# A change to a kernel

A Trainium2 kernel in raw Bass. Each change is traced through the code before it is run; then its result is given, and at the end why.

## The inputs

From the reference program:

~~~python
kernel_name = 'mk_gnn_preln_d2_gnn_r32_e559c8'
~~~

The reference program's inputs, by name, type and shape:

~~~text
x: float32 [512, 1024]
src: int32 [8192]
dst: int32 [8192]
edge_weight: float32 [8192]
L0_gnn_W_hh: float32 [2048, 1024]
L0_gnn_b_hh: float32 [1024]
L0_gnn_W_oo: float32 [2048, 1024]
L0_gnn_b_oo: float32 [1024]
L0_gnn_W_ho: float32 [2048, 1024]
L0_gnn_b_ho: float32 [1024]
L0_gnn_W_a: float32 [1024, 1]
L0_gnn_b_a: float32 [1]
L0_gnn_W_hn: float32 [2048, 1024]
L0_gnn_b_hn: float32 [1024]
L0_gnn_W_on: float32 [2048, 1024]
L0_gnn_b_on: float32 [1024]
L1_gnn_W: float32 [1024, 1024]
L1_gnn_b: float32 [1024]
~~~

## The kernel

This version passes the check below. Parts that the changes do not touch are left out, as marked.

~~~python
from contextlib import ExitStack
import concourse.bass as bass
from concourse import mybir
from concourse.alu_op_type import AluOpType as ALU
ACT = mybir.ActivationFunctionType
AX = mybir.AxisListType
F32, F32R, BF16, F16 = mybir.dt.float32, mybir.dt.float32r, mybir.dt.bfloat16, mybir.dt.float16
F8, I32 = mybir.dt.float8e4, mybir.dt.int32
P = 128
EPS = 1e-5
TINY = 1e-30
BIG = float(2 ** 20)
TILE_HH, TILE_OO = 2, 12
BLOCK_H = 1
def tile_order(T):
    first = 16
    runs = [(0, first, T - first)]
    runs.append((T - first, TILE_OO, first - TILE_OO))
    runs.append((T - TILE_OO, TILE_HH, TILE_OO - TILE_HH))
    runs.append((T - TILE_HH, 0, TILE_HH))
    return runs
class Step:
    def __init__(self, eng, sem):
        self.eng, self.sem, self.n = eng, sem, 0
    def __call__(self, ins):
        self.n += 1
        ins.then_inc(self.sem, 1)
        self.eng.wait_ge(self.sem, self.n)
def build(nc, x, src, dst, edge_w, W_hh, b_hh, W_oo, b_oo, W_ho, b_ho, W_a, b_a, W_hn, b_hn, W_on, b_on,
          W_1, b_1, out):
    N, D = x.shape
    E = src.shape[0]
    B, K, T = N // P, D // P, E // P
    H = D // 2
    CT = 8
    NC = T // CT
    CE = CT * P
    RUNS = tile_order(T)
    kind_of = lambda i: 0 if i < T - TILE_OO else (1 if i < T - TILE_HH else 2)
    kinds = [(W_ho, b_ho), (W_oo, b_oo), (W_hh, b_hh)]
    UNITS = 2 * len(kinds)
    C_TOP = K * UNITS
    C_BOT = C_TOP + 2 * K
    C_L1 = C_BOT + 2 * K
    C_END = C_L1 + K
    def chunk_rows(c):
        if c < C_TOP:
            u, k = c // K, c % K
            w, row = kinds[u // 2][0], (u % 2) * D + k * P
        elif c < C_L1:
            q, k = (c - C_TOP) // K, c % K
            w, row = (W_on, W_hn)[q % 2], (q // 2) * D + k * P
        else:
            w, row = W_1, (c - C_L1) * P
        return w[row:row + P, :]
    with ExitStack() as ctx:
        place = [(nc.sbuf_base + 31) // 32 * 32]
        size = {F32: 4, F32R: 4, I32: 4, BF16: 2, F16: 2, F8: 1}
        def sb(name, shape, dt, over=None):
            n = size[dt]
            for d in shape[1:]:
                n *= d
            at = place[0] if over is None else over
            t = nc.alloc_sbuf_tensor_at(name, shape, dt, offset=at)
            if over is None:
                place[0] += (n + 31) // 32 * 32
                assert place[0] <= nc.sbuf_usable_end, (name, place[0])
            return t, at
        def sem(name):
            return ctx.enter_context(nc.semaphore(name))
        banks = ctx.enter_context(nc.psum_tensor("banks", [P, 8 * H], F32))
        bank = [banks[:, i * H:(i + 1) * H] for i in range(8)]
        xf, _ = sb("xf", [P, B, D], F32)
        fT_hi, _ = sb("fT_hi", [P, K, N], F32R)
        fT_lo, _ = sb("fT_lo", [P, K, N], F32R)
        w_raw, _ = sb("w_raw", [P, 2, D], F32)
        w_hi, _ = sb("w_hi", [P, 4, D], F32R)
        w_lo, _ = sb("w_lo", [P, 4, D], F32R)
        member, at = sb("member", [P, B, E], BF16)
        hn_hi, _ = sb("hn_hi", [P, B, D], F32R, over=at)
        hn_lo, _ = sb("hn_lo", [P, B, D], F32R, over=at + B * D * 4)
        hf, _ = sb("hf", [P, B, D], F32, over=at + 2 * B * D * 4)
        adjwT, _ = sb("adjwT", [P, B, N], F32, over=at + 3 * B * D * 4)
        rows, at = sb("rows", [P, 4, D], F32)
        dst_rep, _ = sb("dst_rep", [P, 4, CE], I32, over=at)
        adjT_hi, _ = sb("adjT_hi", [P, B, N], F32R, over=at)
        adjT_lo, _ = sb("adjT_lo", [P, B, N], F32R, over=at + B * N * 4)
        stage, at = sb("stage", [P, 4, H], F32)
        adj, _ = sb("adj", [P, B, N], F32, over=at)
        pick_dst1, _ = sb("pick_dst1", [P, 2, 3, N], BF16, over=at)
        pick_src1, _ = sb("pick_src1", [P, 2, N], BF16, over=at + 2 * 3 * N * 2)
        wa_rep, _ = sb("wa_rep", [P, D], F32)
        bias, _ = sb("bias", [P, 2, D], F32)
        lift, at = sb("lift", [P, CE], F32)
        ids_row, _ = sb("ids_row", [T, 2, P], I32, over=at)
        ids_rowf, _ = sb("ids_rowf", [T, 3, P], F32, over=at + 2 * P * 4)
        masked, at = sb("masked", [P, CE // 2], BF16)
        e_part, _ = sb("e_part", [P, 3, T], F32, over=at)
        pair_row, _ = sb("pair_row", [1, 3, T // 2], F32, over=at)
        nibble, _ = sb("nibble", [1, T // 8, 4], F32, over=at + 3 * T // 2 * 4)
        pick_src0, _ = sb("pick_src0", [P, 2, N], BF16)
        pick_dst0, _ = sb("pick_dst0", [P, 2, 3, N], BF16)
        pick_src, pick_dst = (pick_src0, pick_src1), (pick_dst0, pick_dst1)
        ident, _ = sb("ident", [P, P], F32)
        node_no, _ = sb("node_no", [P, N], F16)
        zeros, _ = sb("zeros", [P, P], BF16)
        ids_f, _ = sb("ids_f", [P, 3, T], F32)
        ids_i, _ = sb("ids_i", [P, 2, T], I32)
        node_id, _ = sb("node_id", [P, B], F32)
        w_part, _ = sb("w_part", [P, 3, T], F32)
        tile_lo, _ = sb("tile_lo", [T, 2], F32)
        pair_word, _ = sb("pair_word", [1, T // 8], I32)
        part16, _ = sb("part16", [P, T], BF16)
        rest, _ = sb("rest", [P, T], F32)
        logit, at = sb("logit", [P, T], F32)
        ex, _ = sb("ex", [P, T], F32, over=at)
        lb, _ = sb("lb", [P, T], F32)
        lifted, _ = sb("lifted", [P, 2, 32], F32)
        liftT, _ = sb("liftT", [P, 2, 32], F32)
        me, _ = sb("me", [P, T], F32)
        ba_rep, _ = sb("ba_rep", [P, 1], F32)
        ones_f, _ = sb("ones_f", [P, 1], F32)
        ones_b, _ = sb("ones_b", [P, 1], BF16)
        nhalf, _ = sb("nhalf", [P, B], F32)
        stats, _ = sb("stats", [P, B, 2, 6], F32)
        mv, _ = sb("mv", [P, B, 2], F32)
        veps, _ = sb("veps", [P, B], F32)
        rstd, _ = sb("rstd", [P, B], F32)
        count, _ = sb("count", [P, B, NC], F32)
        cmax, _ = sb("cmax", [P, B, 2 * NC], F32)
        deg_in, _ = sb("deg_in", [P, B], F32)
        deg_out, _ = sb("deg_out", [P, B], F32)
        wsum, _ = sb("wsum", [P, B], F32)
        w_out, _ = sb("w_out", [P, B], F32)
        f_dst, _ = sb("f_dst", [P, B], F32)
        f_src, _ = sb("f_src", [P, B], F32)
        rden, _ = sb("rden", [P, B], F32)
        mx, _ = sb("mx", [P, B], F32)
        mrest, _ = sb("mrest", [P, B], F32)
        mpart, _ = sb("mpart", [P, B, 3], BF16)
        table = [[nc.dram_tensor(f"table{k}{s}", [N, D], F32, kind="Internal").ap() for s in range(2)]
                 for k in range(3)]
        h_row = nc.dram_tensor("h_row", [N, D], F32, kind="Internal").ap()
        lift_row = nc.dram_tensor("lift_row", [NC, CT, P], F32, kind="Internal").ap()
        h_out = sem("h_out"); h_back = sem("h_back")
        words_ready = sem("words_ready"); x_in = [sem(f"x_in{b}") for b in range(B)]
        ids_in = sem("ids_in"); wa_in = sem("wa_in")
        dst_in = [sem(f"dst_in{s}") for s in range(4)]
        bias_in = [sem(f"bias_in{s}") for s in range(2)]
        w_in = [sem(f"w_in{s}") for s in range(2)]
        stored = [sem(f"stored{s}") for s in range(4)]
        row_in = [sem(f"row_in{s}") for s in range(4)]
        hi_done = sem("hi_done"); lo_done = sem("lo_done"); chunk_used = sem("chunk_used")
        bank_done = sem("bank_done"); evac = sem("evac")
# ... lines 155 to 164 left out
        mpart_ready = sem("mpart_ready"); me_done = sem("me_done"); arg_ready = sem("arg_ready"); ex_ready = sem("ex_ready")
        adjT_hi_done = sem("adjT_hi_done"); adjT_lo_done = sem("adjT_lo_done")
        hn_hi_done = sem("hn_hi_done"); hn_lo_done = sem("hn_lo_done")
        z_done = sem("z_done"); x_again = sem("x_again")
        x2_step = sem("x2_step"); t_ready = sem("t_ready"); out_ready = sem("out_ready")
        out_stored = [sem(f"out_stored{s}") for s in range(4)]
        def bank_ready(eng, unit, j):
            halves = unit in (UNITS, UNITS + 1)
            seen = 7 * unit - max(0, unit - UNITS) + (((j - 2) % 8) if halves else j)
            if unit == UNITS + 2:
                seen = 7 * UNITS + 2 * 6 + j
            first_chunk = K * unit + K * max(0, unit - UNITS)
            if halves and j == 1:
                eng.wait_ge(chunk_used, first_chunk + 2 * K)
            elif j == 7:
                eng.wait_ge(chunk_used, first_chunk + K)
            else:
                eng.wait_ge(bank_done, seen + (0 if halves and j == 0 else 1))
        MIX = 40
        def pairs_after(i):
            return range(i * (T // 2) // (T - MIX), (i + 1) * (T // 2) // (T - MIX))
        block = ctx.enter_context(nc.Block())
        AB = ((0, 0), (0, 1), (1, 0))
        fT, wS, hn, adjT = (fT_hi, fT_lo), (w_hi, w_lo), (hn_hi, hn_lo), (adjT_hi, adjT_lo)
        @block.sync
        def _(sp):
            for b in range(B):
                sp.dma_start(xf[:, b, :], x[b * P:(b + 1) * P, :]).then_inc(x_in[b], 16)
            for a, arr in enumerate((src, dst, edge_w)):
                tgt = ids_row[:, a, :] if a < 2 else ids_rowf[:, a, :]
                for i0, t0, n in RUNS:
                    sp.dma_start(tgt[i0:i0 + n], arr[t0 * P:(t0 + n) * P].rearrange("(t p) -> t p", p=P)).then_inc(ids_in, 16)
            def load(c):
                if c >= 2:
                    sp.wait_ge(lo_done, c - 1)
                sp.dma_start(w_raw[:, c % 2, :], chunk_rows(c)).then_inc(w_in[c % 2], 16)
            def load_bias(n, vec):
                sp.dma_start(bias[:, n % 2, :], vec.partition_broadcast(P)).then_inc(bias_in[n % 2], 16)
            load(0)
            load(1)
            sp.dma_start(wa_rep[:, :], W_a.rearrange("d o -> (d o)").partition_broadcast(P)).then_inc(wa_in, 16)
            sp.dma_start(ba_rep[:, :], b_a.partition_broadcast(P)).then_inc(wa_in, 16)
            load_bias(0, b_ho)
            load_bias(1, b_oo)
            sp.wait_ge(h_ready, B)
            sp.dma_start(h_row.rearrange("(b p) d -> p b d", p=P), xf[:, :, :]).then_inc(h_out, 16)
            for c in range(2, K + 6):
                load(c)
            for u in range(UNITS):
                for j in range(8):
                    e = 8 * u + j
                    sp.wait_ge(evac, e + 1)
                    m, n = j // 2, j % 2
                    sp.dma_start(table[u // 2][u % 2][m * P:(m + 1) * P, n * H:(n + 1) * H],
                                 stage[:, e % 4, :]).then_inc(stored[e % 4], 16)
                if u % 2 == 1:
                    load_bias(2 + u // 2, (b_hh, b_on, b_hn)[u // 2])
                for c in range(K * (u + 1) + 6, K * (u + 2) + 6):
                    load(c)
            for c in range(C_TOP + 6 + K, C_BOT + 4):
                load(c)
            sp.wait_ge(evac, 8 * UNITS + 8)
            load_bias(5, b_1)
            sp.wait_ge(me_done, 1)
            sp.dma_start(hf[:, :, :], h_row.rearrange("(b p) d -> p b d", p=P)).then_inc(h_back, 16)
            sp.wait_ge(hn_lo_done, B)
            for c in range(C_BOT + 4, C_BOT + 6):
                load(c)
            for b in range(B):
                sp.dma_start(hf[:, b, :], x[b * P:(b + 1) * P, :]).then_inc(x_again, 16)
# ... lines 235 to 243 left out
        def _(pool):
            pool.memset(ident[:, :], 0.0).then_inc(consts2, 1)
            pool.iota(node_no[:, :], [[1, N]], base=0, channel_multiplier=0,
                      allow_small_or_imprecise_dtypes=True).then_inc(consts, 1)
            pool.iota(node_id[:, :], [[P, B]], base=0, channel_multiplier=1,
                      allow_small_or_imprecise_dtypes=True).then_inc(consts, 1)
            pool.memset(ones_f[:, :], 1.0).then_inc(consts, 1)
            pool.memset(ones_b[:, :], 1.0).then_inc(consts, 1)
# ... lines 252 to 257 left out
            def power(n, dst_t, src_t, ready, done):
                pool.wait_ge(ready, n)
                pool.tensor_tensor(dst_t[:, :], src_t[:, :], nhalf[:, :], ALU.pow).then_inc(done, 1)
            power(1, rstd, veps, var_ready, rstd_ready)
            pool.wait_ge(ids_ready, 1)
            def fetch_src(i, kind, s, lap):
                pool.indirect_dma_start(out=rows[:, s, :], out_offset=None, in_=table[kind][0],
                                        in_offset=bass.IndirectOffsetOnAxis(ap=ids_i[:, 0, i:i + 1], axis=0)
                                        ).then_inc(row_in[s], 16)
            def add_dst(i, kind, s, lap):
                pool.wait_ge(row_in[s], lap * 32 + 16)
                pool.indirect_dma_start(out=rows[:, s, :], out_offset=None, in_=table[kind][1],
                                        in_offset=bass.IndirectOffsetOnAxis(ap=ids_i[:, 1, i:i + 1], axis=0),
                                        compute_op=ALU.add).then_inc(row_in[s], 16)
            def tables_stored(kind):
                for s in range(4):
                    pool.wait_ge(stored[s], 16 * 4 * (kind + 1))
            tables_stored(0)
            AHEAD = 2
            def step(i):
                j = i + AHEAD
                if j < T:
                    if kind_of(j) != kind_of(j - 1):
                        tables_stored(kind_of(j))
                    if j >= 4:
                        pool.wait_ge(edge_done, j - 3)
                    fetch_src(j, kind_of(j), j % 4, j // 4)
                add_dst(i, kind_of(i), i % 4, i // 4)
            for i in range(AHEAD):
                fetch_src(i, 0, i, 0)
            for i in range(T):
                step(i)
            power(1, f_dst, wsum, wsum_ready, fac_ready)
            power(1, f_src, w_out, wdeg_ready, fac_ready)
            power(2, rstd, veps, var_ready, rstd_ready)
            power(3, rstd, veps, var_ready, rstd_ready)
        @block.scalar
        def _(act):
            def dst_rep_load(c):
                i0 = c * CT
                for p0, t0, n in RUNS:
                    a, z = max(i0, p0), min(i0 + CT, p0 + n)
                    if a < z:
                        t = t0 + a - p0
                        act.dma_start(dst_rep[:, c % 4, (a - i0) * P:(z - i0) * P],
                                      dst[t * P:(t + z - a) * P].partition_broadcast(P)).then_inc(dst_in[c % 4], 16)
            for b in range(B):
                act.wait_ge(h_pre, b + 1)
                act.activation(xf[:, b, :], xf[:, b, :], ACT.Relu).then_inc(h_ready, 1)
            for c in range(4):
                dst_rep_load(c)
# ... lines 309 to 311 left out
            def hi_quad(c0, lap, pe_free):
                for r in range(4):
                    act.wait_ge(w_in[r % 2], lap * 32 + 16 * (r // 2 + 1))
                    if pe_free:
                        act.wait_ge(chunk_used, c0 + (r - 3))
                    act.activation(w_hi[:, r, :], w_raw[:, r % 2, :], ACT.Copy).then_inc(hi_done, 1)
            def evacuate(u):
                for j in range(8):
                    e = 8 * u + j
                    bank_ready(act, u, j)
                    if e >= 4:
                        act.wait_ge(stored[e % 4], 16 * (e // 4))
                    act.activation(stage[:, e % 4, :], bank[j][:, :], ACT.Copy).then_inc(evac, 1)
            def replicate_lift(c):
                act.wait_ge(lift_ready, c + 1)
                for a in range(0, P, 32):
                    act.dma_start(lift_row[c, :, a:a + 32], liftT[a:a + CT, c % 2, :]).then_inc(lift_out, 16)
                act.wait_ge(lift_out, 16 * 4 * (c + 1))
                if c >= 1:
                    act.wait_ge(max_done, 2 * B * c)
                act.dma_start(lift[:, :], lift_row[c].rearrange("t p -> (t p)").partition_broadcast(P)).then_inc(lift_in, 16)
# ... lines 333 to 335 left out
                dst_rep_load(c)
            for u in range(UNITS):
                with act.Fori(2 * u + 1, 2 * u + 3) as q:
                    hi_quad(q * 4, q, True)
                if u % 2 == 0:
                    evacuate(u)
                if u >= 3:
                    replicate_lift(u - 3)
            with act.Fori(2 * UNITS + 1, 2 * UNITS + 3) as q:
                hi_quad(q * 4, q, True)
            replicate_lift(3)
            with act.Fori(2 * UNITS + 3, 2 * UNITS + 4) as q:
                hi_quad(q * 4, q, True)
            replicate_lift(4)
            mine = [0]
            def pick_odd(pair, slot, waits):
                if waits is not None:
                    act.wait_ge(adj_done, waits)
                t = pair * 2 + 1
                gap = pick_src[slot][:, 1, :].bitcast(F16)
                act.activation(gap, node_no[:, :], ACT.Abs, bias=ids_f[:, 0, t:t + 1], scale=-1.0).then_inc(own_act, 1)
                mine[0] += 1
                act.wait_ge(own_act, mine[0])
                act.activation(pick_src[slot][:, 1, :], gap, ACT.Relu, bias=ones_f[:, 0:1], scale=-1.0
                               ).then_inc(odd_ready, 1)
            for i in range(T - MIX):
                for pair in pairs_after(i):
                    if pair == 1:
                        for s in range(4):
                            act.wait_ge(stored[s], 2 * 16 * UNITS)
                    pick_odd(pair, pair % 2, pair - 1 if pair >= 2 else None)
                if i % CT == CT - 1:
                    replicate_lift(MIX // CT + i // CT)
            hi_quad(C_BOT, C_BOT // 4, True)
            act.wait_ge(arg_ready, 1)
            act.activation(ex[:, :], me[:, :], ACT.Exp, scale=-1.0).then_inc(ex_ready, 1)
            for pair in range(T // 2):
                if pair == 1:
                    act.wait_ge(adjT_done, B)
                pick_odd(pair, pair % 2, T // 2 + pair - 1)
                if pair % CT == CT - 1:
                    act.wait_ge(h_back, 16)
                    b = pair // CT
                    act.activation(hn_hi[:, b, :], hf[:, b, :], ACT.Copy).then_inc(hn_hi_done, 1)
            for s in range(B):
                act.wait_ge(adjT_done, B + s + 1)
                act.activation(adjT_hi[:, s, :], bank[4 + s][:, :], ACT.Copy).then_inc(adjT_hi_done, 1)
            for f in range(K):
                act.wait_ge(z_done, f + 1)
                act.activation(fT_hi[:, f, :], bank[f][:, :], ACT.Copy).then_inc(fT_hi_done, 1)
            for s in range(B):
                act.activation(adjT_hi[:, s, :], adjwT[:, s, :], ACT.Copy).then_inc(adjT_hi_done, 1)
            with act.Fori(C_BOT // 4 + 1, C_L1 // 4) as q:
                hi_quad(q * 4, q, True)
# ... lines 390 to 398 left out
        def _(dve):
            step = Step(dve, own)
            def build_member(c):
                dve.wait_ge(dst_in[c % 4], 16 * dst_loads(c))
                for b in range(B):
                    ins = dve.tensor_scalar(member[:, b, c * CE:(c + 1) * CE], dst_rep[:, c % 4, :],
                                            node_id[:, b:b + 1], 0.0, ALU.is_equal, ALU.add,
                                            accum_out=count[:, b, c:c + 1])
                ins.then_inc(member_done, 1)
            def dst_loads(c):
                total = 0
                for cc in range(c % 4, c + 1, 4):
                    for p0, t0, n in RUNS:
                        total += max(cc * CT, p0) < min(cc * CT + CT, p0 + n)
                return total
# ... lines 414 to 451 left out
            def split3(parts, whole, n):
                src_ap = whole
                for k in range(3):
                    step(dve.tensor_copy(part16[:, :], src_ap))
                    step(dve.tensor_copy(parts[:, k, :], part16[:, :]))
                    if k < 2:
                        step(dve.tensor_tensor(rest[:, :], src_ap, parts[:, k, :], ALU.subtract))
                        src_ap = rest[:, :]
            for f in range(K):
                dve.wait_ge(fT_hi_done, f + 1)
                dve.tensor_tensor(fT_lo[:, f, :], bank[f][:, :], fT_hi[:, f, :].bitcast(F32), ALU.subtract
                                  ).then_inc(fT_lo_done, 1)
            def lo(c0, r, pe_free):
                dve.wait_ge(hi_done, c0 + (r + 1))
                if pe_free:
                    dve.wait_ge(chunk_used, c0 + (r - 3))
                dve.tensor_tensor(w_lo[:, r, :], w_raw[:, r % 2, :], w_hi[:, r, :].bitcast(F32), ALU.subtract
                                  ).then_inc(lo_done, 1)
            def edge(i, r, lap):
                dve.wait_ge(row_in[r], lap * 32 + 32)
                dve.scalar_tensor_tensor(rows[:, r, :], rows[:, r, :], 0.0, wa_rep[:, :], ALU.max, ALU.mult,
                                         accum_out=logit[:, bass.ds(i, 1)]).then_inc(edge_done, 1)
            def lift_chunk(c):
                a, z = c * CT, (c + 1) * CT
                dve.wait_ge(edge_done, z)
                step(dve.tensor_scalar(lb[:, a:z], logit[:, a:z], ba_rep[:, 0:1], None, ALU.add))
                step(dve.tensor_scalar(lifted[:, c % 2, 0:CT], lb[:, a:z], BIG, None, ALU.add))
                if c >= 2:
                    dve.wait_ge(lift_out, 16 * 4 * (c - 1))
                dve.transpose(liftT[:, c % 2, :], lifted[:, c % 2, :]).then_inc(lift_ready, 1)
            def chunk_max(c):
                dve.wait_ge(lift_in, 16 * (c + 1))
                for n in range(2 * B):
                    b, h = n // 2, n % 2
                    a, z = h * CE // 2, (h + 1) * CE // 2
                    if c or n:
                        dve.wait_ge(max_done, 2 * B * c + n)
                    dve.tensor_tensor_reduce(masked[:, :], lift[:, a:z], member[:, b, c * CE + a:c * CE + z], 1.0, 0.0,
                                             ALU.mult, ALU.max, cmax[:, b, 2 * c + h:2 * c + h + 1]).then_inc(max_done, 1)
            def evacuate(u):
                kind = u // 2
                dve.wait_ge(bias_in[kind % 2], 16 * (kind // 2 + 1))
                for j in range(8):
                    e = 8 * u + j
                    bank_ready(dve, u, j)
                    dve.wait_ge(stored[e % 4], 16 * (e // 4))
                    n = j % 2
                    dve.tensor_tensor(stage[:, e % 4, :], bank[j][:, :], bias[:, kind % 2, n * H:(n + 1) * H],
                                      ALU.add).then_inc(evac, 1)
# ... lines 501 to 508 left out
            for u in range(UNITS + 1):
# ... lines 510 to 516 left out
                if u == 0:
                    for c in range(4, NC):
                        build_member(c)
                    dve.wait_ge(member_done, NC)
                    step(dve.tensor_reduce(deg_in[:, :], count[:, :, :], AX.X, ALU.add))
                if u >= 2:
                    lift_chunk(u - 2)
                if u >= 4:
                    chunk_max(u - 4)
            with dve.Fori(2 * UNITS + 3, 2 * UNITS + 4) as q:
                for r in range(4):
                    lo(q * 4, r, True)
            dve.wait_ge(bias_in[1], 32)
            dve.wait_ge(bias_in[0], 48)
            dve.wait_ge(h_out, 16)
            for j in (2, 3, 4, 5, 6, 7, 0, 1):
                m, n = j // 2, j % 2
                bank_ready(dve, UNITS, j)
                dve.tensor_tensor(xf[:, m, n * H:(n + 1) * H], bank[j][:, :],
                                  bias[:, 0 if m < BLOCK_H else 1, n * H:(n + 1) * H], ALU.add).then_inc(evac, 1)
            def spread(word, k, pair, slot, parts, waits):
                if waits is not None:
                    dve.wait_ge(adj_done, waits)
                lo_b, hi_b = dve.snap((word >> (4 * k)) & 3), dve.snap((word >> (4 * k + 2)) & 3)
                with dve.Fori(lo_b, hi_b + 1) as b:
                    for r in range(2):
                        t = pair * 2 + r
                        for p in range(3):
                            dve.tensor_scalar(pick_dst[slot][:, r, p, bass.ds(b * P, P)], node_no[:, bass.ds(b * P, P)],
                                              ids_f[:, 1, bass.ds(t, 1)], parts[:, p, bass.ds(t, 1)],
                                              ALU.is_equal, ALU.mult)
                dve.tensor_scalar(pick_src[slot][:, 0, :], node_no[:, :], ids_f[:, 0, bass.ds(pair * 2, 1)], None,
                                  ALU.is_equal).then_inc(pair_ready, 1)
            def pair_blocks(q):
                return dve.value_load(pair_word[0:1, bass.ds(q, 1)], min_val=0, max_val=16 ** 4 - 1)
            for i in range(T - MIX):
                t = MIX + i
                edge(t, t % 4, t // 4)
                for pair in pairs_after(i):
                    if pair == 1:
                        for s in range(4):
                            dve.wait_ge(stored[s], 2 * 16 * UNITS)
                    if pair % 4 == 0:
                        word = pair_blocks(pair // 4)
                    spread(word, pair % 4, pair, pair % 2, w_part, pair - 1 if pair >= 2 else None)
                if t % CT == CT - 1:
                    lift_chunk(t // CT)
                if t == T - 1:
                    for r in range(4):
                        lo(C_BOT, r, True)
                if i == 0:
                    chunk_max(3)
                elif i % CT == 4:
                    chunk_max(4 + i // CT)
            dve.wait_ge(adj_full, 1)
            for b in range(B):
                ins = dve.tensor_reduce(wsum[:, b:b + 1], bank[b][:, :], AX.X, ALU.add)
                dve.tensor_copy(adj[:, b, :], bank[b][:, :]).then_inc(adj_ready, 1)
            step(ins)
            step(dve.tensor_scalar(wsum[:, :], wsum[:, :], TINY, None, ALU.max))
# ... lines 577 to 581 left out
            step(dve.tensor_scalar(mrest[:, :], bank[6][:, 0:B], TINY, None, ALU.max))
            dve.tensor_tensor(w_out[:, :], mrest[:, :], deg_out[:, :], ALU.mult).then_inc(wdeg_ready, 1)
            chunk_max(7)
            dve.wait_ge(max_done, 2 * B * NC)
            step(dve.tensor_reduce(mx[:, :], cmax[:, :, :], AX.X, ALU.max))
            left = mx
# ... lines 588 to 621 left out
            for b in range(B):
                dve.tensor_scalar(adj[:, b, :], bank[b][:, :], rden[:, b:b + 1], None, ALU.mult).then_inc(adj_ready, 1)
            def low_of(dst_t, s, psum, hi_t, hi_sem, hi_n, done):
                dve.wait_ge(hi_sem, hi_n)
                dve.tensor_tensor(dst_t[:, s, :], psum, hi_t[:, s, :].bitcast(F32), ALU.subtract).then_inc(done, 1)
            for s in range(B):
                low_of(adjT_lo, s, bank[4 + s][:, :], adjT_hi, adjT_hi_done, s + 1, adjT_lo_done)
# ... lines 629 to 636 left out
                lo(C_L1, r, True)
            dve.wait_ge(x_again, 16 * B)
            for g, blocks in enumerate(((1, 2, 3), (0,))):
                for m in blocks:
                    for n in range(2):
                        j, a, z = 2 * m + n, n * H, (n + 1) * H
                        bank_ready(dve, UNITS + 1, j)
                        step(dve.tensor_tensor(xf[:, m, a:z], bank[j][:, :], xf[:, m, a:z], ALU.add))
                        ins = dve.scalar_tensor_tensor(xf[:, m, a:z], xf[:, m, a:z], 0.0, hf[:, m, a:z], ALU.max,
                                                       ALU.add)
                        ins.then_inc(x2_step, 1)
                    dve.wait_ge(x2_step, 2 * ((m - 1) % B) + 2)
                norm_stats(blocks)
                b0, b1 = blocks[0], blocks[-1] + 1
                if g == 0:
                    step(dve.memset(mv[:, 0, 1:2], 1.0))
                dve.tensor_scalar(veps[:, :], mv[:, :, 1], EPS, None, ALU.add).then_inc(var_ready, 1)
                dve.wait_ge(rstd_ready, 2 + g)
                step(dve.tensor_tensor(rstd[:, b0:b1], rstd[:, b0:b1], f_src[:, b0:b1], ALU.mult))
                for m in blocks:
                    dve.tensor_scalar(hf[:, m, :], xf[:, m, :], mv[:, m, 0:1], rstd[:, m:m + 1], ALU.subtract,
                                      ALU.mult).then_inc(h_pre, 1)
                for m in blocks:
                    n = (m - 1) % B
                    dve.wait_ge(hn_hi_done, B + n + 1)
                    dve.scalar_tensor_tensor(hn_lo[:, m, :], hf[:, m, :], 0.0, hn_hi[:, m, :].bitcast(F32), ALU.max,
                                             ALU.subtract).then_inc(hn_lo_done, 1)
            for f in range(K):
                low_of(fT_lo, f, bank[f][:, :], fT_hi, fT_hi_done, 2 * K + f + 1, fT_lo_done)
            for r in range(4):
                lo(C_L1 + 4, r, True)
            dve.wait_ge(bias_in[1], 48)
            for j in range(8):
                m, n = j // 2, j % 2
                a, z = n * H, (n + 1) * H
                bank_ready(dve, UNITS + 2, j)
                if j >= 4:
                    dve.wait_ge(out_stored[j % 4], 16)
                step(dve.tensor_tensor(stage[:, j % 4, :], bank[j][:, :], bias[:, 1, a:z], ALU.add))
                dve.scalar_tensor_tensor(stage[:, j % 4, :], stage[:, j % 4, :], 0.0, xf[:, m, a:z], ALU.max,
                                         ALU.add).then_inc(out_ready, 1)
        @block.tensor
        def _(pe):
# ... lines 680 to 693 left out
            def chunk(c, k, slot, banks, evac_wait):
                pe.wait_ge(lo_done, c + 1)
                for j in banks:
                    if k == 0 and evac_wait is not None:
                        pe.wait_ge(evac, evac_wait + (j + 1))
                    m, n = j // 2, j % 2
                    for p, (a, b) in enumerate(AB):
                        ins = pe.matmul(bank[j][:, :], fT[a][:, k, m * P:(m + 1) * P],
                                        wS[b][:, slot, n * H:(n + 1) * H],
                                        start=(k == 0 and p == 0), stop=(k == K - 1 and p == 2))
                    if k == K - 1 and j != banks[-1]:
                        ins.then_inc(bank_done, 1)
                ins.then_inc(chunk_used, 1)
            ALL = range(8)
            pe.wait_ge(fT_lo_done, K)
# ... lines 709 to 711 left out
                for k in range(K):
                    chunk(u * K + k, k, k % 4, ALL, u * 8 - 8)
            for k in range(K):
                chunk(C_TOP + k, k, k % 4, range(2, 8), 8 * UNITS - 8)
            for k in range(K):
                chunk(C_TOP + K + k, k, k % 4, range(2), 8 * UNITS - 8)
            def adj_clear():
                for b in range(B):
                    pe.matmul(bank[b][:, :], zeros[:, :], node_no[:, :], start=True, stop=True)
                pe.matmul(bank[4][:, 0:B], zeros[:, :], node_no[:, 0:B], start=True, stop=True)
            def adj_close(deg):
                if deg:
                    pe.matmul(bank[4][:, 0:B], zeros[:, :], node_no[:, 0:B], start=False, stop=True,
                              skip_group_check=True)
                for b in range(B):
                    ins = pe.matmul(bank[b][:, :], zeros[:, :], node_no[:, :], start=False, stop=True,
                                    skip_group_check=True)
                ins.then_inc(adj_full, 1)
            def adj_sum(first_pair, deg):
                with pe.Fori(0, T // 8) as q:
                    word = pe.value_load(pair_word[0:1, bass.ds(q, 1)], min_val=0, max_val=16 ** 4 - 1)
                    for k in range(4):
                        slot = k % 2
                        lo, hi = pe.snap((word >> (4 * k)) & 3), pe.snap((word >> (4 * k + 2)) & 3)
                        pe.wait_ge(pair_ready, q * 4 + (first_pair + k + 1))
                        pe.wait_ge(odd_ready, q * 4 + (first_pair + k + 1))
                        if deg:
                            for r in range(2):
                                for b in range(B):
                                    pe.matmul(bank[4][:, b:b + 1], pick_src[slot][:, r, b * P:(b + 1) * P],
                                              ones_b[:, :], start=False, stop=True, skip_group_check=True)
                        with pe.Fori(lo, hi + 1) as b:
                            for r in range(2):
                                for p in range(3):
                                    pe.matmul(banks[:, bass.ds(b * H, H)], pick_dst[slot][:, r, p, bass.ds(b * P, P)],
                                              pick_src[slot][:, r, :], start=False, stop=True, skip_group_check=True)
                        pe.matmul(bank[4][:, 0:B], zeros[:, :], node_no[:, 0:B], start=False, stop=True,
                                  skip_group_check=True).then_inc(adj_done, 1)
            def transpose_adj(n):
                for b in range(B):
                    pe.wait_ge(adj_ready, n + b + 1)
                for s in range(B):
                    for b in range(B):
                        ins = pe.transpose(bank[4 + s][:, b * P:(b + 1) * P], adj[:, b, s * P:(s + 1) * P], ident[:, :])
                    ins.then_inc(adjT_done, 1)
            pe.wait_ge(evac, 8 * UNITS + 8)
            adj_clear()
            adj_sum(0, True)
            adj_close(True)
            pe.wait_ge(adj_ready, B)
            for s in range(B):
                for b in range(B):
# ... lines 764 to 804 left out
_INS = ["x", "src", "dst", "edge_weight", "L0_gnn_W_hh", "L0_gnn_b_hh", "L0_gnn_W_oo", "L0_gnn_b_oo", "L0_gnn_W_ho",
        "L0_gnn_b_ho", "L0_gnn_W_a", "L0_gnn_b_a", "L0_gnn_W_hn", "L0_gnn_b_hn", "L0_gnn_W_on", "L0_gnn_b_on",
        "L1_gnn_W", "L1_gnn_b"]
def kernel(**inputs):
# ... lines 809 to 814 left out
    for name in _INS:
        a = _np.ascontiguousarray(inputs[name])
        arrays[f"in_{name}_dram"] = a
        args.append(nc.dram_tensor(f"in_{name}_dram", a.shape, _mybir.dt.from_np(a.dtype), kind="ExternalInput").ap())
    out = nc.dram_tensor("out_0_dram", inputs["x"].shape, _mybir.dt.float32, kind="ExternalOutput").ap()
# ... lines 820 to 823 left out
~~~

## The check

Each version is built for the chip and then run in the instruction-level simulator with its race detector on. The run must end, and the outputs must be finite and agree with the reference within bounds. A version can fail by a data race, a semaphore race, a deadlock, NaN or inf, wrong values, a read of memory that it has not written, or a refusal by the build. The simulator fills memory that was never written with NaN and refuses most reads of bytes that still belong to an earlier tile.

## Change 1, to the kernel above

~~~diff
--- before.py
+++ after.py
@@ -36,20 +36,25 @@
     NC = T // CT
     CE = CT * P
     RUNS = tile_order(T)
-    kind_of = lambda i: 0 if i < T - TILE_OO else (1 if i < T - TILE_HH else 2)
-    kinds = [(W_ho, b_ho), (W_oo, b_oo), (W_hh, b_hh)]
+    TE = T - TILE_HH
+    kind_of = lambda i: 0 if i < T - TILE_OO else 1
+    kinds = [(W_ho, b_ho), (W_oo, b_oo)]
     UNITS = 2 * len(kinds)
     C_TOP = K * UNITS
-    C_BOT = C_TOP + 2 * K
+    C_HH = C_TOP + 2 * K
+    C_BOT = C_HH + 2 * K
     C_L1 = C_BOT + 2 * K
     C_END = C_L1 + K
     def chunk_rows(c):
         if c < C_TOP:
             u, k = c // K, c % K
             w, row = kinds[u // 2][0], (u % 2) * D + k * P
+        elif C_HH <= c < C_BOT:
+            w, row = W_hh, (c - C_HH) * P
         elif c < C_L1:
-            q, k = (c - C_TOP) // K, c % K
-            w, row = (W_on, W_hn)[q % 2], (q // 2) * D + k * P
+            bottom = c >= C_BOT
+            q, k = (c - (C_BOT if bottom else C_TOP)) // K, c % K
+            w, row = (W_on, W_hn)[q], bottom * D + k * P
         else:
             w, row = W_1, (c - C_L1) * P
         return w[row:row + P, :]
@@ -86,6 +91,7 @@
         adjT_hi, _ = sb("adjT_hi", [P, B, N], F32R, over=at)
         adjT_lo, _ = sb("adjT_lo", [P, B, N], F32R, over=at + B * N * 4)
         stage, at = sb("stage", [P, 4, H], F32)
+        h_edge, _ = sb("h_edge", [P, TILE_HH, D], F32, over=at)
         adj, _ = sb("adj", [P, B, N], F32, over=at)
         pick_dst1, _ = sb("pick_dst1", [P, 2, 3, N], BF16, over=at)
         pick_src1, _ = sb("pick_src1", [P, 2, N], BF16, over=at + 2 * 3 * N * 2)
@@ -142,7 +148,7 @@
                  for k in range(3)]
         h_row = nc.dram_tensor("h_row", [N, D], F32, kind="Internal").ap()
         lift_row = nc.dram_tensor("lift_row", [NC, CT, P], F32, kind="Internal").ap()
-        h_out = sem("h_out"); h_back = sem("h_back")
+        h_out = sem("h_out"); hh_in = [sem(f"hh_in{r}") for r in range(TILE_HH)]; hhT_ready = sem("hhT_ready"); hh_hi_done = sem("hh_hi_done"); hh_lo_done = sem("hh_lo_done"); hh_logits = sem("hh_logits"); h_back = sem("h_back")
         words_ready = sem("words_ready"); x_in = [sem(f"x_in{b}") for b in range(B)]
         ids_in = sem("ids_in"); wa_in = sem("wa_in")
         dst_in = [sem(f"dst_in{s}") for s in range(4)]
@@ -168,21 +174,23 @@
         z_done = sem("z_done"); x_again = sem("x_again")
         x2_step = sem("x2_step"); t_ready = sem("t_ready"); out_ready = sem("out_ready")
         out_stored = [sem(f"out_stored{s}") for s in range(4)]
+        TOP, HH, BOT, L1 = UNITS, UNITS + 1, UNITS + 2, UNITS + 3
+        first_chunk = {TOP: C_TOP, HH: C_HH, BOT: C_BOT, L1: C_L1}
+        done_before = {TOP: 7 * UNITS, HH: 7 * UNITS + 6, BOT: 7 * UNITS + 9, L1: 7 * UNITS + 15}
         def bank_ready(eng, unit, j):
-            halves = unit in (UNITS, UNITS + 1)
-            seen = 7 * unit - max(0, unit - UNITS) + (((j - 2) % 8) if halves else j)
-            if unit == UNITS + 2:
-                seen = 7 * UNITS + 2 * 6 + j
-            first_chunk = K * unit + K * max(0, unit - UNITS)
-            if halves and j == 1:
-                eng.wait_ge(chunk_used, first_chunk + 2 * K)
-            elif j == 7:
-                eng.wait_ge(chunk_used, first_chunk + K)
+            first, before = first_chunk.get(unit, K * unit), done_before.get(unit, 7 * unit)
+            if unit in (TOP, BOT):
+                if j in (1, 7):
+                    eng.wait_ge(chunk_used, first + (2 * K if j == 1 else K))
+                else:
+                    eng.wait_ge(bank_done, before + (j - 1 if j > 1 else 6))
+            elif j == (3 if unit == HH else 7):
+                eng.wait_ge(chunk_used, first + (2 * K if unit == HH else K))
             else:
-                eng.wait_ge(bank_done, seen + (0 if halves and j == 0 else 1))
-        MIX = 40
+                eng.wait_ge(bank_done, before + j + 1)
+        MIX = 34
         def pairs_after(i):
-            return range(i * (T // 2) // (T - MIX), (i + 1) * (T // 2) // (T - MIX))
+            return range(i * (T // 2) // (TE - MIX), (i + 1) * (T // 2) // (TE - MIX))
         block = ctx.enter_context(nc.Block())
         AB = ((0, 0), (0, 1), (1, 0))
         fT, wS, hn, adjT = (fT_hi, fT_lo), (w_hi, w_lo), (hn_hi, hn_lo), (adjT_hi, adjT_lo)
@@ -218,13 +226,16 @@
                     sp.dma_start(table[u // 2][u % 2][m * P:(m + 1) * P, n * H:(n + 1) * H],
                                  stage[:, e % 4, :]).then_inc(stored[e % 4], 16)
                 if u % 2 == 1:
-                    load_bias(2 + u // 2, (b_hh, b_on, b_hn)[u // 2])
+                    load_bias(2 + u // 2, (b_hn, b_on)[u // 2])
                 for c in range(K * (u + 1) + 6, K * (u + 2) + 6):
                     load(c)
-            for c in range(C_TOP + 6 + K, C_BOT + 4):
+            for c in range(C_TOP + 6 + K, C_HH + 6):
                 load(c)
             sp.wait_ge(evac, 8 * UNITS + 8)
+            load_bias(4, b_hh)
             load_bias(5, b_1)
+            for c in range(C_HH + 6, C_BOT + 4):
+                load(c)
             sp.wait_ge(me_done, 1)
             sp.dma_start(hf[:, :, :], h_row.rearrange("(b p) d -> p b d", p=P)).then_inc(h_back, 16)
             sp.wait_ge(hn_lo_done, B)
@@ -276,7 +287,7 @@
             AHEAD = 2
             def step(i):
                 j = i + AHEAD
-                if j < T:
+                if j < TE:
                     if kind_of(j) != kind_of(j - 1):
                         tables_stored(kind_of(j))
                     if j >= 4:
@@ -285,7 +296,21 @@
                 add_dst(i, kind_of(i), i % 4, i // 4)
             for i in range(AHEAD):
                 fetch_src(i, 0, i, 0)
-            for i in range(T):
+            def fetch_h(side):
+                for r in range(TILE_HH):
+                    i = TE + r
+                    pool.indirect_dma_start(out=h_edge[:, r, :], out_offset=None, in_=h_row,
+                                            in_offset=bass.IndirectOffsetOnAxis(ap=ids_i[:, side, i:i + 1], axis=0)
+                                            ).then_inc(hh_in[r], 16)
+            for i in range(TE):
+                if i == 22:
+                    for s in range(4):
+                        pool.wait_ge(stored[s], 2 * 16 * UNITS)
+                    pool.wait_ge(h_out, 16)
+                    fetch_h(0)
+                if i == 29:
+                    pool.wait_ge(hhT_ready, K // 2)
+                    fetch_h(1)
                 step(i)
             power(1, f_dst, wsum, wsum_ready, fac_ready)
             power(1, f_src, w_out, wdeg_ready, fac_ready)
@@ -339,14 +364,26 @@
                     hi_quad(q * 4, q, True)
                 if u % 2 == 0:
                     evacuate(u)
-                if u >= 3:
-                    replicate_lift(u - 3)
+                if u == 3:
+                    replicate_lift(0)
             with act.Fori(2 * UNITS + 1, 2 * UNITS + 3) as q:
                 hi_quad(q * 4, q, True)
+            replicate_lift(1)
+            hi_quad(C_HH - 4, C_HH // 4 - 1, True)
+            def high_of_edges(side):
+                for g in range(K // 2):
+                    act.wait_ge(hhT_ready, side * (K // 2) + g + 1)
+                    act.activation(fT_hi[:, 2 * g:2 * g + 2, side * 2 * P:(side + 1) * 2 * P],
+                                   bank[4 + g].rearrange("p (f e) -> p f e", f=2), ACT.Copy).then_inc(hh_hi_done, 1)
+            hi_quad(C_HH, C_HH // 4, True)
+            act.wait_ge(chunk_used, C_HH)
+            high_of_edges(0)
+            hi_quad(C_HH + 4, C_HH // 4 + 1, True)
+            high_of_edges(1)
+            replicate_lift(2)
+            with act.Fori(C_HH // 4 + 2, C_HH // 4 + 4) as q:
+                hi_quad(q * 4, q, True)
             replicate_lift(3)
-            with act.Fori(2 * UNITS + 3, 2 * UNITS + 4) as q:
-                hi_quad(q * 4, q, True)
-            replicate_lift(4)
             mine = [0]
             def pick_odd(pair, slot, waits):
                 if waits is not None:
@@ -358,14 +395,13 @@
                 act.wait_ge(own_act, mine[0])
                 act.activation(pick_src[slot][:, 1, :], gap, ACT.Relu, bias=ones_f[:, 0:1], scale=-1.0
                                ).then_inc(odd_ready, 1)
-            for i in range(T - MIX):
-                for pair in pairs_after(i):
+            for t in range(MIX, TE):
+                for pair in pairs_after(t - MIX):
                     if pair == 1:
-                        for s in range(4):
-                            act.wait_ge(stored[s], 2 * 16 * UNITS)
+                        act.wait_ge(hh_logits, TILE_HH)
                     pick_odd(pair, pair % 2, pair - 1 if pair >= 2 else None)
-                if i % CT == CT - 1:
-                    replicate_lift(MIX // CT + i // CT)
+                if t % CT == CT - 1 or t == TE - 1:
+                    replicate_lift(t // CT)
             hi_quad(C_BOT, C_BOT // 4, True)
             act.wait_ge(arg_ready, 1)
             act.activation(ex[:, :], me[:, :], ACT.Exp, scale=-1.0).then_inc(ex_ready, 1)
@@ -473,7 +509,9 @@
                                          accum_out=logit[:, bass.ds(i, 1)]).then_inc(edge_done, 1)
             def lift_chunk(c):
                 a, z = c * CT, (c + 1) * CT
-                dve.wait_ge(edge_done, z)
+                dve.wait_ge(edge_done, min(z, TE))
+                if c == NC - 1:
+                    dve.wait_ge(hh_logits, TILE_HH)
                 step(dve.tensor_scalar(lb[:, a:z], logit[:, a:z], ba_rep[:, 0:1], None, ALU.add))
                 step(dve.tensor_scalar(lifted[:, c % 2, 0:CT], lb[:, a:z], BIG, None, ALU.add))
                 if c >= 2:
@@ -521,19 +559,52 @@
                     step(dve.tensor_reduce(deg_in[:, :], count[:, :, :], AX.X, ALU.add))
                 if u >= 2:
                     lift_chunk(u - 2)
-                if u >= 4:
-                    chunk_max(u - 4)
-            with dve.Fori(2 * UNITS + 3, 2 * UNITS + 4) as q:
+            at_edge = 8 * (UNITS - 1)
+            dve.wait_ge(bias_in[1], 32)
+            dve.wait_ge(bias_in[0], 32)
+            dve.wait_ge(h_out, 16)
+            def keep_top(banks):
+                for j in banks:
+                    m, n = j // 2, j % 2
+                    bank_ready(dve, TOP, j)
+                    dve.tensor_tensor(xf[:, m, n * H:(n + 1) * H], bank[j][:, :],
+                                      bias[:, 0 if m < BLOCK_H else 1, n * H:(n + 1) * H], ALU.add).then_inc(evac, 1)
+            def low_of_edges(side):
+                for g in range(K // 2):
+                    dve.wait_ge(hh_hi_done, side * (K // 2) + g + 1)
+                    part = (slice(None), slice(2 * g, 2 * g + 2), slice(side * 2 * P, (side + 1) * 2 * P))
+                    dve.tensor_tensor(fT_lo[part], bank[4 + g].rearrange("p (f e) -> p f e", f=2),
+                                      fT_hi[part].bitcast(F32), ALU.subtract).then_inc(hh_lo_done, 1)
+            def lo_and_edges(c0, i):
                 for r in range(4):
-                    lo(q * 4, r, True)
-            dve.wait_ge(bias_in[1], 32)
+                    lo(c0, r, True)
+                    if r % 2 == 1:
+                        edge(i + r // 2, (i + r // 2) % 4, (i + r // 2) // 4)
+            keep_top(range(2, 8))
+            lo_and_edges(C_HH - 4, at_edge)
+            chunk_max(0)
+            for r in range(4):
+                lo(C_HH, r, True)
+            keep_top(range(2))
+            low_of_edges(0)
+            edge(at_edge + 2, (at_edge + 2) % 4, (at_edge + 2) // 4)
+            edge(at_edge + 3, (at_edge + 3) % 4, (at_edge + 3) // 4)
+            lo_and_edges(C_HH + 4, at_edge + 4)
+            low_of_edges(1)
+            chunk_max(1)
+            lo_and_edges(C_HH + 8, at_edge + 6)
+            lift_chunk(3)
+            lo_and_edges(C_HH + 12, at_edge + 8)
+            chunk_max(2)
             dve.wait_ge(bias_in[0], 48)
-            dve.wait_ge(h_out, 16)
-            for j in (2, 3, 4, 5, 6, 7, 0, 1):
-                m, n = j // 2, j % 2
-                bank_ready(dve, UNITS, j)
-                dve.tensor_tensor(xf[:, m, n * H:(n + 1) * H], bank[j][:, :],
-                                  bias[:, 0 if m < BLOCK_H else 1, n * H:(n + 1) * H], ALU.add).then_inc(evac, 1)
+            for r in range(TILE_HH):
+                for n in range(2):
+                    bank_ready(dve, HH, 2 * r + n)
+                    ins = dve.tensor_tensor(h_edge[:, r, n * H:(n + 1) * H], bank[2 * r + n][:, :],
+                                            bias[:, 0, n * H:(n + 1) * H], ALU.add)
+                step(ins)
+                dve.scalar_tensor_tensor(h_edge[:, r, :], h_edge[:, r, :], 0.0, wa_rep[:, :], ALU.max, ALU.mult,
+                                         accum_out=logit[:, TE + r:TE + r + 1]).then_inc(hh_logits, 1)
             def spread(word, k, pair, slot, parts, waits):
                 if waits is not None:
                     dve.wait_ge(adj_done, waits)
@@ -549,25 +620,20 @@
                                   ALU.is_equal).then_inc(pair_ready, 1)
             def pair_blocks(q):
                 return dve.value_load(pair_word[0:1, bass.ds(q, 1)], min_val=0, max_val=16 ** 4 - 1)
-            for i in range(T - MIX):
-                t = MIX + i
+            for t in range(MIX, TE):
                 edge(t, t % 4, t // 4)
-                for pair in pairs_after(i):
+                for pair in pairs_after(t - MIX):
                     if pair == 1:
-                        for s in range(4):
-                            dve.wait_ge(stored[s], 2 * 16 * UNITS)
+                        dve.wait_ge(hh_logits, TILE_HH)
                     if pair % 4 == 0:
                         word = pair_blocks(pair // 4)
                     spread(word, pair % 4, pair, pair % 2, w_part, pair - 1 if pair >= 2 else None)
-                if t % CT == CT - 1:
+                if t % CT == CT - 1 or t == TE - 1:
                     lift_chunk(t // CT)
-                if t == T - 1:
-                    for r in range(4):
-                        lo(C_BOT, r, True)
-                if i == 0:
-                    chunk_max(3)
-                elif i % CT == 4:
-                    chunk_max(4 + i // CT)
+                if t == MIX + 2 or t > MIX + 2 and t % CT == 3:
+                    chunk_max((t - 8) // CT)
+            for r in range(4):
+                lo(C_BOT, r, True)
             dve.wait_ge(adj_full, 1)
             for b in range(B):
                 ins = dve.tensor_reduce(wsum[:, b:b + 1], bank[b][:, :], AX.X, ALU.add)
@@ -640,7 +706,7 @@
                 for m in blocks:
                     for n in range(2):
                         j, a, z = 2 * m + n, n * H, (n + 1) * H
-                        bank_ready(dve, UNITS + 1, j)
+                        bank_ready(dve, BOT, j)
                         step(dve.tensor_tensor(xf[:, m, a:z], bank[j][:, :], xf[:, m, a:z], ALU.add))
                         ins = dve.scalar_tensor_tensor(xf[:, m, a:z], xf[:, m, a:z], 0.0, hf[:, m, a:z], ALU.max,
                                                        ALU.add)
@@ -669,7 +735,7 @@
             for j in range(8):
                 m, n = j // 2, j % 2
                 a, z = n * H, (n + 1) * H
-                bank_ready(dve, UNITS + 2, j)
+                bank_ready(dve, L1, j)
                 if j >= 4:
                     dve.wait_ge(out_stored[j % 4], 16)
                 step(dve.tensor_tensor(stage[:, j % 4, :], bank[j][:, :], bias[:, 1, a:z], ALU.add))
@@ -715,6 +781,37 @@
                 chunk(C_TOP + k, k, k % 4, range(2, 8), 8 * UNITS - 8)
             for k in range(K):
                 chunk(C_TOP + K + k, k, k % 4, range(2), 8 * UNITS - 8)
+            def transpose_edges(side):
+                for r in range(TILE_HH):
+                    pe.wait_ge(hh_in[r], 16 * (side + 1))
+                for g in range(K // 2):
+                    if side == 0:
+                        pe.wait_ge(evac, 8 * UNITS + g + 3)
+                    else:
+                        pe.wait_ge(hh_lo_done, g + 1)
+                    for i in range(2):
+                        for r in range(TILE_HH):
+                            f = 2 * g + i
+                            ins = pe.transpose(bank[4 + g][:, (2 * i + r) * P:(2 * i + r + 1) * P],
+                                               h_edge[:, r, f * P:(f + 1) * P], ident[:, :])
+                    ins.then_inc(hhT_ready, 1)
+            transpose_edges(0)
+            pe.wait_ge(evac, 8 * UNITS + 8)
+            for k in range(2 * K):
+                if k == K - 2:
+                    transpose_edges(1)
+                side = k // K
+                pe.wait_ge(hh_lo_done, side * (K // 2) + (k % K) // 2 + 1)
+                pe.wait_ge(lo_done, C_HH + k + 1)
+                for j in range(2 * TILE_HH):
+                    r, n = j // 2, j % 2
+                    for p, (a, b) in enumerate(AB):
+                        ins = pe.matmul(bank[j][:, :], fT[a][:, k % K, (2 * side + r) * P:(2 * side + r + 1) * P],
+                                        wS[b][:, k % 4, n * H:(n + 1) * H],
+                                        start=(k == 0 and p == 0), stop=(k == 2 * K - 1 and p == 2))
+                    if k == 2 * K - 1 and j < 2 * TILE_HH - 1:
+                        ins.then_inc(bank_done, 1)
+                ins.then_inc(chunk_used, 1)
             def adj_clear():
                 for b in range(B):
                     pe.matmul(bank[b][:, :], zeros[:, :], node_no[:, :], start=True, stop=True)
@@ -754,7 +851,8 @@
                     for b in range(B):
                         ins = pe.transpose(bank[4 + s][:, b * P:(b + 1) * P], adj[:, b, s * P:(s + 1) * P], ident[:, :])
                     ins.then_inc(adjT_done, 1)
-            pe.wait_ge(evac, 8 * UNITS + 8)
+            pe.wait_ge(hh_logits, TILE_HH)
+            pe.wait_ge(hh_lo_done, K)
             adj_clear()
             adj_sum(0, True)
             adj_close(True)
~~~

### Trace

**Step 1. Hunks in order.**
- Setup: `TE = T - TILE_HH`, two `kinds`, so `UNITS` goes from 6 to 4. `C_HH` is new, and `chunk_rows` gains a W_hh range.
- `h_edge` [P,2,D] F32 is laid over `stage`.
- New semaphores: `hh_in`, `hhT_ready`, `hh_hi_done`, `hh_lo_done`, `hh_logits`.
- `bank_ready` is rewritten with tables; `MIX` becomes 34; `pairs_after` uses `TE`.
- sync: the bias order changes to b_hn, b_on, b_hh, b_1, and the load ranges move.
- gpsimd: row fetches stop at `TE`; `fetch_h(0)` runs at i=22 and `fetch_h(1)` at i=29.
- scalar: the `hi_quad`, `replicate_lift` and `high_of_edges` order after the unit loop is new.
- vector: `chunk_max` leaves the unit loop. `keep_top`, `low_of_edges` and `lo_and_edges` are new, with an HH evacuation into `h_edge`.
- tensor: `transpose_edges`, 2K HH chunks on banks 0–3, and new waits before `adj_clear`.

**Step 2. Constants.** The PSUM tensor has 8·H fp32 columns and one matmul output fills a bank, so H=512, D=1024, K=8. Unit evacuation uses m=j//2 over 8 banks, so B=4 and N=512. `chunk_max(7)` is the last chunk, so NC=8, T=64, TE=62. New values: C_TOP=32, C_HH=48, C_BOT=64, C_L1=80.

**Step 3. `chunk_rows`.** c=32 gives W_on row 0; c=40 gives W_hn row 0; c=48..63 gives W_hh rows 0..1920; c=64 gives W_on row 1024. These are the intended rows. Slot k%4 equals c%4 throughout, because every unit starts at a multiple of 8.

**Step 4. Do the `bank_ready` counts match the increments?** Full units give 7 `bank_done` each, so 28 before TOP. TOP gives 5 + 1, so HH starts at 34. HH increments for j=0..2, so BOT starts at 37. BOT gives 6, so L1 starts at 43. `done_before` holds 28, 34, 37, 43. HH j=3 waits `chunk_used` 48+16=64. The counts agree.

**Step 5. Bias slots.** `load_bias(2)` puts b_hn in slot 0 and `load_bias(3)` puts b_on in slot 1. `keep_top` reads slot 0 for m=0 and slot 1 otherwise, after both semaphores reach 32. b_hh overwrites slot 0 only after `sp.wait_ge(evac, 8 * UNITS + 8)`, which is 40, when every `keep_top` read is done. That order holds.

**Step 6. Is `h_edge` safe over `stage`?** `stage` is 4·512·4 = 8192 bytes; `h_edge` is 2·1024·4 = 8192. `pool.wait_ge(stored[s], 2 * 16 * UNITS)` waits for 128 per slot, which is 4 units × 2 stores × 16, so all stage stores have landed. `fetch_h(1)` waits `hhT_ready` ≥ 4, after the side-0 transposes have read the buffer. Slot-1 picks wait `hh_logits`. Nothing is left unordered there.

**Step 7. fT reuse and transposes.** Scalar waits `chunk_used` ≥ 48 before it overwrites columns of `fT_hi`, so TOP has finished reading. Transposes into bank 4+g wait `evac` 35+g, which matches the third to sixth increments of `keep_top(range(2, 8))`. The columns (2i+r)·128 agree with the `f=2` view.

**Step 8. The scalar queue after the unit loop.** The `hi_quad` calls are counted first. Within the loop u=0..3 covers q=1..8. Then `act.Fori(2 * UNITS + 1, 2 * UNITS + 3)` covers q=9 and 10. With quad 0 earlier, that makes `hi_done` = 44, chunks 0..43. The next lines are
`replicate_lift(1)`
`hi_quad(C_HH - 4, C_HH // 4 - 1, True)`
so chunk 44's high part comes only after `replicate_lift(1)` lets go of the queue.

Inside `replicate_lift(1)`: `lift_ready` ≥ 2 is met by `lift_chunk(1)` in the vector loop at u=3, and `lift_out` ≥ 128 is met by its own DMAs. Then `if c >= 1: act.wait_ge(max_done, 2 * B * c)` asks for `max_done` ≥ 8.

Question: who brings `max_done` to 8 at that point?

**Step 9. The vector side.** `max_done` is raised in `chunk_max`, whose own waits `2 * B * c + n` require exactly its own running count. Reaching 8 needs all eight instructions of `chunk_max(0)`. The removed lines `if u >= 4: chunk_max(u - 4)` used to issue it at the end of loop trip u=4. The only printed call for chunk 0 is now:
`keep_top(range(2, 8))`
`lo_and_edges(C_HH - 4, at_edge)`
`chunk_max(0)`

Could the unprinted body of the unit loop (its first lines) call it? The old calls already covered 0, 1, 2 in the loop, 3 at i=0, 4..6 at i=4, 12, 20, and 7 later: each chunk exactly once. A further call would break the exact counts, so none is hidden there.

**Step 10. Does `lo_and_edges(44, 24)` depend on the blocked scalar instruction?** Its first trip is `lo(44, 0, True)`, which does `dve.wait_ge(hi_done, c0 + (r + 1))`, that is `hi_done` ≥ 45. Scalar has given 44, and the 45th is the first activation of `hi_quad(44, 11, True)`, behind `replicate_lift(1)`.

The cycle is:
- scalar waits `max_done` ≥ 8, which vector issues after `lo(44..47)`;
- vector waits `hi_done` ≥ 45, which scalar issues after that wait.

Each engine's waits and instructions stand in one program stream, and the Trainium skill gives ScalarE and VectorE as strict FIFO, so neither can pass its wait. No third engine increments either semaphore in the printed code: PE raises `chunk_used` and `bank_done`, sync raises DMA semaphores, gpsimd raises the row semaphores.

**Step 11. Was the old order free of this?** Formerly `replicate_lift(1)` ran at u=4 after quads 9 and 10, and vector's trip u=4 needed only chunks 36..43 before `chunk_max(0)`. The cycle is new: `chunk_max(0)` moved behind quad 11, while `replicate_lift(1)` stayed ahead of it.

**Step 12. Do both engines reach these points?** Vector trip u=4 needs edges up to 23, hence gpsimd past i=22, which waits `stored` = 128 and `h_out`. Unit 3's evacuation is in trip u=3, and its stores precede loads 38..45, so that wait is met. `keep_top(range(2, 8))` needs TOP's first half, chunks 32..39, whose low parts are done in the loop. Both engines therefore arrive and stop. PE then waits `lo_done` ≥ 45 for chunk 44, sync stalls on `lo_done` for the next load, and gpsimd stalls on `edge_done`.

**Step 13. Remaining places, briefly.** `lift_chunk(7)` waits `edge_done` 62 and `hh_logits`. `pairs_after` divides by 28 on scalar and vector alike. The late `adj_clear` waits cover bank readers. None adds a fault ahead of the stall.

**Step 14. Weighing.** The stall of steps 8 to 10 holds on every schedule, since it rests only on program order and two counts. Everything met earlier closes. The forecast is that execution stops part-way with scalar and vector waiting on each other, and no output is finished.

Verdict before the run: it deadlocks (chance of passing: 3 in 100).

### Result

The version deadlocked.

~~~text
DeadlockException: Deadlock detected!
simulate(): machine quiescent with 40 timeline(s) still parked — deadlock:
  core 0 I-1226: parked on SemWait { wait: SyncWait { sync_type: semaphore, id: 154, ant_name: Some("max_done"), wait_mode: sem_ge_imm, wait_value: Some(8), wait_reg: None }, receive_overhead_ns: 4 }
  core 0 I-2273: parked on SemWait { wait: SyncWait { sync_type: semaphore, id: 131, ant_name: Some("hi_done"), wait_mode: sem_ge_imm, wait_value: Some(45), wait_reg: None }, receive_overhead_ns: 11 }
  core 0 I-299: parked on SemWait { wait: SyncWait { sync_type: semaphore, id: 132, ant_name: Some("lo_done"), wait_mode: sem_ge_imm, wait_value: Some(45), wait_reg: None }, receive_overhead_ns: 0 }
  core 0 I-658: parked on SemWait { wait: SyncWait { sync_type: semaphore, id: 150, ant_name: Some("edge_done"), wait_mode: sem_ge_imm, wait_value: Some(25), wait_reg: None }, receive_overhead_ns: 8 }
  core 0 I-7764: parked on SemWait { wait: SyncWait { sync_type: semaphore, id: 132, ant_name: Some("lo_done"), wait_mode: sem_ge_imm, wait_value: Some(45), wait_reg: None }, receive_overhead_ns: 29 }
[cut]
~~~

## Trying a fix

Steps 8 to 10 found this cycle: I-1226 is `replicate_lift(1)` waiting `max_done` 8, and I-2273 is `lo(44, 0, True)` waiting `hi_done` 45. The repair must issue `hi_quad(C_HH - 4, ...)` before that `max_done` wait, keeping the new vector order. The shown `lo_done` 45 and `edge_done` 25 waits follow.

~~~diff
--- before.py
+++ after.py
@@ -369,6 +369,6 @@
             with act.Fori(2 * UNITS + 1, 2 * UNITS + 3) as q:
                 hi_quad(q * 4, q, True)
+            hi_quad(C_HH - 4, C_HH // 4 - 1, True)
             replicate_lift(1)
-            hi_quad(C_HH - 4, C_HH // 4 - 1, True)
             def high_of_edges(side):
                 for g in range(K // 2):
~~~

Quad 11 brings `hi_done` to 48 without `max_done`, so vector reaches `chunk_max(0)`, which needs only `replicate_lift(0)`. `replicate_lift(1)` then frees quad 12. `replicate_lift(2)` needs `chunk_max(1)`, before chunk 56's low part; `replicate_lift(3)` needs `chunk_max(2)`, after quads 14 and 15. Both orders close, as do the loop's later pairs. No count or space changes. The remaining risk is a fault in the HH phase that the stall hid. Chance of passing: 88 in 100.

The patched version passed the check.

The pass confirms that the two engines no longer wait on each other and that the HH phase hid no second fault in the simulator; the patched version was not run on a chip. The swap cures the fault and keeps the whole change. It gives up only the earlier place of the `lift_row` DMAs of `replicate_lift(1)`, which now follow quad 11. Moving `chunk_max(0)` ahead of `lo_and_edges(C_HH - 4, at_edge)` would also break the cycle.

## Why change 1 failed

The deciding rule comes from the code and the message: a `wait_ge` in an engine's stream holds what that engine issues later, so two engines must not each wait for what the other issues after its own wait. Before the change, `chunk_max(0)` ran in vector trip u=4, which needed no quad 11. A chip would hang as well (not run): the Trainium skill's page on debugging hangs names unsatisfiable semaphore waits as a cause.

The trace in hindsight. The forecast of a deadlock was right. Step 10 decided it, on the counts of steps 8 and 9, and these hold on a recount.

Steps 9, 11 and 12 leaned on the left-out start of the vector unit loop. Step 9 inferred from the old calls that no `chunk_max` hides there, and the parked `max_done` wait agrees with that. Its word "exactly" is too strong: `wait_ge` asks for at least its count, so a further call would let later waits pass early and would not stop them. Step 8's quad 0 stands in left-out scalar lines too, and the parked `hi_done` wait shows that the count was still below 45. `edge_done` stopped short of 25, which agrees with step 12's edges up to 23. The pass of the patched version settles, for the simulator, the places closed in steps 3 to 7 and 13.

To carry over. When a change moves a producing call on one engine behind new work, such as `chunk_max(0)` behind the low parts of another quad, list what that work waits for. Then check that the other engine issues it before its own wait on the moved call.
